# A change to a kernel

A Trainium2 kernel in raw Bass. Each change is traced through the code before it is run; then its result is given, and at the end why.

## The inputs

From the reference program:

~~~python
kernel_name = 'mk_seq_postln_d2_jaxref_r8_9a7290'
~~~

The reference program's inputs, by name, type and shape:

~~~text
L0_attn_hidden_states: float32 [8, 512, 128]
L0_attn_Wq: float32 [128, 1024]
L0_attn_Wk: float32 [128, 1024]
L0_attn_Wv: float32 [128, 1024]
L0_attn_Wo: float32 [1024, 128]
L0_attn_rel_bias_table: float32 [32, 16]
L0_ffn_gate_W: float32 [128, 8]
L0_ffn_gate_b: float32 [8]
L0_ffn_W1: float32 [8, 128, 256]
L0_ffn_b1: float32 [8, 256]
L0_ffn_W2: float32 [8, 256, 128]
L0_ffn_b2: float32 [8, 128]
L0_ffn_ln_gamma: float32 [128]
L0_ffn_ln_beta: float32 [128]
L1_attn_qkv_w: float32 [128, 384]
L1_attn_qkv_b: float32 [384]
L1_attn_qn_scale: float32 [8]
L1_attn_qn_bias: float32 [8]
L1_attn_kn_scale: float32 [8]
L1_attn_kn_bias: float32 [8]
L1_attn_ttt_gate: float32 [128, 512]
L1_attn_ttt_val: float32 [128, 512]
L1_attn_ttt_proj: float32 [512, 128]
L1_attn_proj_w: float32 [128, 128]
L1_attn_proj_b: float32 [128]
L1_ffn_norm_weight: float32 [128]
L1_ffn_router_weight: float32 [16, 128]
L1_ffn_router_bias: float32 [16]
L1_ffn_fc1_weight: float32 [16, 512, 128]
L1_ffn_fc1_bias: float32 [16, 512]
L1_ffn_fc2_weight: float32 [16, 128, 512]
L1_ffn_fc2_bias: float32 [16, 128]
~~~

## The kernel

This version passes the check below. Parts that the changes do not touch are left out, as marked.

~~~python
from contextlib import ExitStack
import math
import numpy as np
import concourse.bass as bass
from concourse import mybir
from concourse.alu_op_type import AluOpType as ALU
F32 = mybir.dt.float32
F32R = mybir.dt.float32r
BF16 = mybir.dt.bfloat16
I32 = mybir.dt.int32
U32 = mybir.dt.uint32
ACT = mybir.ActivationFunctionType
AX = mybir.AxisListType
P = 128
D = 128
BATCH, SEQ = 8, 512
# ... lines 17 to 32 left out
class Core:
# ... lines 34 to 37 left out
    def sem(self, name):
        self.n += 1
        self.semaphores.append(self.nc.alloc_semaphore(f"{name}_{self.n}"))
        return self.semaphores[-1]
# ... lines 42 to 45 left out
    def sb(self, stack, name, shape, dt=F32):
        self.n += 1
        return stack.enter_context(self.nc.sbuf_tensor(f"{name}_{self.n}", shape, dt))
    def ps(self, stack, name, shape, dt=F32):
        self.n += 1
        return stack.enter_context(self.nc.psum_tensor(f"{name}_{self.n}", shape, dt))
# ... lines 52 to 70 left out
        block = st.enter_context(nc.Block())
# ... lines 72 to 90 left out
        def _(pool):
            pool.memset(ident[:, :], 0.0).then_inc(zeroed, 1)
            pool.wait_ge(zeroed, 1)
            pool.affine_select(out=ident[:, :], in_=ident[:, :], compare_op=ALU.not_equal, fill=1.0,
                               base=0, pattern=[[-1, P]], channel_multiplier=1).then_inc(ident_ready, 1)
            pool.wait_ge(wv_hi_ready, 1)
            pool.tensor_tensor(wv_lo[:, :], wv[:, :], wv_hi[:, :].bitcast(F32), ALU.subtract)
# ... lines 98 to 131 left out
        def _(act):
            act.wait_ge(line_done, 1)
            for c in range(2):
                act.copy(line[:, c * SEQ:(c + 1) * SEQ], flat(x_ps[c][0:HEADS, :, :])).then_inc(line_copied, 1)
            for r in range(PAIRS):
                act.wait_ge(fold_done, r + 1)
                for a in range(2):
                    act.activation(g_hi[:, 2 * r + a, :], folded[r % 2][a][:, 0, :], ACT.Copy, scale=scale).then_inc(g_hi_ready, 1)
                act.wait_ge(x_turned, r + 1)
                act.copy(xT_hi[:, r * SEQ:(r + 1) * SEQ], flat(x_ps[r % 2][:, :, :])).then_inc(x_hi_ready, 1)
            act.wait_ge(wv_in, 16)
            act.copy(wv_hi[:, :], wv[:, :]).then_inc(wv_hi_ready, 1)
# ... lines 144 to 167 left out
        block = st.enter_context(nc.Block())
        @block.tensor
        def _(pe):
            for c in range(CHUNKS):
                if c >= 4:
                    pe.wait_ge(by_act if c % 2 == 0 else by_dve, (c - 4) // 2 + 1)
                for j in range(4):
                    mm = pe.transpose(bank[c % 4][:, j, :], src[:, 4 * c + j, :], ident[:, :])
                mm.then_inc(turn_done, 1)
        @block.scalar
        def _(act):
            for c in range(0, CHUNKS, 2):
                act.wait_ge(turn_done, c + 1)
                act.copy(dst[:, c * 512:(c + 1) * 512], bank[c % 4][:, :, :].rearrange("p a b -> p (a b)")).then_inc(by_act, 1)
        @block.vector
        def _(dve):
            for c in range(1, CHUNKS, 2):
                dve.wait_ge(turn_done, c + 1)
                dve.tensor_copy(dst[:, c * 512:(c + 1) * 512], bank[c % 4][:, :, :].rearrange("p a b -> p (a b)")).then_inc(by_dve, 1)
# ... lines 187 to 192 left out
        block = st.enter_context(nc.Block())
        @block.tensor
        def _(pe):
            for c in range(CHUNKS):
                if c >= 4:
                    pe.wait_ge(lo_ready, c - 3)
                for j in range(4):
                    mm = pe.transpose(bank[c % 4][:, j, :], src[:, 4 * c + j, :], ident[:, :])
                mm.then_inc(turn_done, 1)
        @block.scalar
        def _(act):
            for c in range(CHUNKS):
                act.wait_ge(turn_done, c + 1)
                act.copy(hi[:, c * 512:(c + 1) * 512], flat(bank[c % 4][:, :, :])).then_inc(hi_ready, 1)
        @block.vector
        def _(dve):
            for c in range(CHUNKS):
                dve.wait_ge(hi_ready, c + 1)
                dve.tensor_tensor(lo[:, c * 512:(c + 1) * 512], flat(bank[c % 4][:, :, :]), hi[:, c * 512:(c + 1) * 512].bitcast(F32),
                                  ALU.subtract).then_inc(lo_ready, 1)
PASSES = ((0, 0), (0, 1), (1, 0))
def attention(core, keep):
    nc = core.nc
    x, ident, wo, bias = (keep[k] for k in ("x", "ident", "wo", "bias"))
    xT, g, wv = keep["xT_parts"], keep["g_parts"], keep["wv_parts"]
    QT = SEQ // P
    ITEMS, PAIRS = HEADS * BATCH, HEADS // 2
    GROUP = 4
    GW = GROUP * D_KV
    with ExitStack() as st:
# ... lines 223 to 226 left out
        val = two("val", [P, QT, 2 * GW], F32R)
# ... lines 228 to 237 left out
        block = st.enter_context(nc.Block())
# ... lines 239 to 247 left out
        after = lambda n, k: not isinstance(n, int) or n >= k
# ... lines 249 to 445 left out
def layernorm(core, src, dst, after=None):
    nc = core.nc
    GROUPS, G = 4, TILES // 4
    with ExitStack() as st:
# ... lines 450 to 452 left out
        summed, meaned, centred, squared, var_ready, var_eps, std_ready, inv_ready, scaled, finished = (core.sem("ln_" + n) for n in (
            "summed", "meaned", "centred", "squared", "var_ready", "var_eps", "std_ready", "inv_ready", "scaled", "finished"))
        block = st.enter_context(nc.Block())
# ... lines 456 to 481 left out
        def _(act):
            for g in range(GROUPS):
                act.wait_ge(centred, g + 1)
                if g >= 2:
                    act.wait_ge(var_ready, g - 1)
                act.activation(sq[g % 2][:, :, :], dst[:, tiles[g], :], ACT.Square).then_inc(squared, 1)
            act.wait_ge(var_eps, 1)
            act.activation(std[:, :], var[:, :], ACT.Sqrt).then_inc(std_ready, 1)
        @block.gpsimd
        def _(pool):
# ... lines 492 to 494 left out
            pool.wait_ge(inv_ready, 1)
            for g in range(1, GROUPS, 2):
                pool.wait_ge(squared, g + 1)
# ... lines 498 to 512 left out
def flat(ap):
    return ap.rearrange("p a b -> p (a b)")
E_0, H_0 = 8, 256
def gates_0(core, ins, keep):
    nc = core.nc
    xT, hot, top = keep["xT"], keep["hot"], keep["top"]
    with ExitStack() as st:
# ... lines 520 to 524 left out
        logits_done, did, exp_done, rank_ready = (core.sem(n) for n in ("logits_done", "did", "exp_done", "rank_ready"))
        block = st.enter_context(nc.Block())
# ... lines 527 to 529 left out
        def _(pool):
            pool.iota(rank[:, :], pattern=[[-1, E_0]], base=E_0, channel_multiplier=0,
                      allow_small_or_imprecise_dtypes=True).then_inc(rank_ready, 1)
        @block.tensor
        def _(pe):
            pe.wait_ge(g_in, 32)
            for k in range(TILES):
                mm = pe.matmul(logit_ps[:, k, :], xT[:, k * P:(k + 1) * P], gw[:, :], start=True, stop=True)
            mm.then_inc(logits_done, 1)
        @block.scalar
        def _(act):
            act.wait_ge(did, 3)
            act.activation(w[:, :, :], w[:, :, :], ACT.Exp).then_inc(exp_done, 1)
# ... lines 543 to 568 left out
SLOT_GROUPS = (N_TOK + E_0 * (PAIR * P - 1)) // (PAIR * P) + 1
SLOT_TILES = PAIR * SLOT_GROUPS
def places_0(core, keep):
# ... lines 572 to 574 left out
    with ExitStack() as st:
        ones, before = core.sb(st, "ones", [P, P]), core.sb(st, "before", [P, P])
# ... lines 577 to 588 left out
        ones_ready, const_ready, counted, did, tiled, weighed, turned_back = (core.sem(n) for n in (
            "ones_ready", "const_ready", "counted", "did", "tiled", "weighed", "turned_back"))
        block = st.enter_context(nc.Block())
# ... lines 592 to 626 left out
        def _(dve):
# ... lines 628 to 657 left out
            for i in range(R):
                then(dve.tensor_tensor(in_tile[i][:, :, :], high[:, i, :].unsqueeze(2).to_broadcast([P, TILES, S]),
                                       tile_no[:, :].unsqueeze(1).to_broadcast([P, TILES, S]), ALU.is_equal))
                dve.tensor_tensor(in_lane[i][:, :, :], low[:, i, :].unsqueeze(2).to_broadcast([P, TILES, P]),
                                  lane[:, :].unsqueeze(1).to_broadcast([P, TILES, P]), ALU.is_equal).then_inc(tiled, 1)
# ... lines 663 to 676 left out
def experts_0(core, keep, i):
# ... lines 678 to 682 left out
    G, F, RING = PAIR, H_0 // P, 4
    GROUPS = SLOT_GROUPS
    with ExitStack() as st:
# ... lines 686 to 693 left out
        (one_ready, ids_ready, x_turned, x_ready, rest_ready, h_done, hs_ready, h_turned, hT_ready, y_done, y_ready, row_ready) = (core.sem(n) for n in names)
        gathered, sent = [core.sem(f"gathered{j}") for j in range(RING)], [core.sem(f"sent{j}") for j in range(RING)]
        block = st.enter_context(nc.Block())
# ... lines 697 to 730 left out
        def _(pe):
            if i == 0:
                pe.wait_ge(keep["w_in"], 96)
# ... lines 734 to 773 left out
        def _(act):
            def step(n, p):
                if live(n):
# ... lines 777 to 779 left out
                    act.copy(flat(xgT[p % 2][:, :, :]), x_ps[p % 2][:, 0:G * P]).then_inc(x_ready, 1)
                    if again(n, RING):
                        act.wait_ge(row_ready, n - RING + 1)
                    act.copy(rest[p][:, :, :], xg[p][:, :, IN_W - D:]).then_inc(rest_ready, 1)
# ... lines 784 to 791 left out
        def _(dve):
            if i == 0:
                dve.wait_ge(keep["w_in"], 96)
            def step(n, p):
                m, q = n - 1, (p - 1) % 2
                if live(m):
# ... lines 798 to 801 left out
                    dve.tensor_tensor(hs[q][:, :, :], h_ps[q][:, :].rearrange("p (g h) -> p g h", g=G),
                                      b1[:, bass.ds(e, 1), :].to_broadcast([P, G, H_0]), ALU.add).then_inc(hs_ready, 1)
                m, q, r = n - 3, (p - 1) % 2, (p - 3) % RING
                if live(m):
# ... lines 806 to 809 left out
                    dve.tensor_tensor(y[q][:, :, :], y_ps[q][:, 0:G * D].rearrange("p (g d) -> p g d", g=G),
                                      b2[:, bass.ds(e, 1), :].to_broadcast([P, G, D]), ALU.add).then_inc(y_ready, 1)
# ... lines 812 to 823 left out
        def _(sp):
            def step(n, p):
                m, r = n - 3, (p - 3) % RING
                if live(m):
                    sp.wait_ge(row_ready, m + 1)
                    sp.dma_start(result.rearrange("(j p) w -> p j w", p=P)[:, bass.ds(G * m, G), :], row[r][:, :, :]).then_inc(sent[r], 16)
            run(sp, step)
            for r in range(RING):
                sp.wait_ge(sent[r], 16 * (GROUPS // RING))
def finish_0(core, keep, gamma, beta):
    nc = core.nc
    x = keep["x"]
    GROUPS, G = 4, TILES // 4
    with ExitStack() as st:
# ... lines 838 to 841 left out
        did, finished = core.sem("fdid"), core.sem("finished")
        fetched = [core.sem(f"fetched{g}") for g in range(GROUPS)]
        centred, squared, var_ready, rooted, inv_ready = ([core.sem(f"{n}{i}") for i in range(2)] for n in (
            "fcentred", "fsquared", "fvar_ready", "frooted", "finv_ready"))
        block = st.enter_context(nc.Block())
        tiles = [slice(g * G, (g + 1) * G) for g in range(GROUPS)]
        by_token = lambda v, g: v[:, tiles[g]].unsqueeze(2).to_broadcast([P, G, D])
        along = lambda v, n: v[:, :].unsqueeze(1).to_broadcast([P, n, D])
        @block.gpsimd
        def _(pool):
            for t in range(TILES):
                pool.indirect_dma_start(out=f[:, t, :], out_offset=None, in_=keep["last_rows"],
                                        in_offset=bass.IndirectOffsetOnAxis(ap=keep["home"][:, t:t + 1], axis=0)).then_inc(fetched[t // G], 16)
        @block.vector
        def _(dve):
# ... lines 857 to 866 left out
            def variance(k, g):
                dve.wait_ge(squared[k], g + 1)
                then(dve.tensor_reduce(var[k][:, tiles[g]], sq[k][:, :, :], AX.X, ALU.add))
                dve.tensor_scalar(var[k][:, tiles[g]], var[k][:, tiles[g]], 1.0 / D, LN_EPS, ALU.mult, ALU.add).then_inc(var_ready[k], 1)
            def invert(k, g):
                dve.wait_ge(rooted[k], g + 1)
                dve.reciprocal(inv[k][:, tiles[g]], std[k][:, tiles[g]]).then_inc(inv_ready[k], 1)
            then(dve.tensor_tensor(plus[:, :, :], x[:, :, :], along(beta, TILES), ALU.add))
            for g in range(GROUPS + 1):
                if g < GROUPS:
# ... lines 877 to 880 left out
                if g < GROUPS:
# ... lines 882 to 884 left out
                if g < GROUPS:
                    invert(0, g)
                    dve.wait_ge(inv_ready[0], g + 1)
# ... lines 888 to 892 left out
        def _(act):
            def square(k, g):
# ... lines 895 to 897 left out
                act.activation(sq[k][:, :, :], f[:, tiles[g], :], ACT.Square).then_inc(squared[k], 1)
            def root(k, g):
                act.wait_ge(var_ready[k], g + 1)
                act.activation(std[k][:, tiles[g]], var[k][:, tiles[g]], ACT.Sqrt).then_inc(rooted[k], 1)
            for g in range(GROUPS + 1):
                if g < GROUPS:
# ... lines 904 to 906 left out
                if g < GROUPS:
                    root(0, g)
                if g >= 1:
                    act.wait_ge(inv_ready[1], g)
                    for t in range((g - 1) * G, g * G):
                        act.activation(x[:, t, :], f[:, t, :], ACT.Copy, scale=inv[1][:, t:t + 1]).then_inc(finished, 1)
                if g < GROUPS:
                    square(1, g)
            act.wait_ge(finished, TILES)
def ffn_0(core, ins, keep):
# ... lines 917 to 921 left out
    with ExitStack() as st:
# ... lines 923 to 929 left out
        keep["w_in"], keep["x_out"] = w_in, x_out = core.sem("w_in"), core.sem("x_out")
        keep["gw"], keep["gb"], keep["g_in"] = gw, gb, g_in = core.sb(st, "gw", [P, E_0]), core.sb(st, "gb", [P, E_0]), core.sem("g_in")
        with ExitStack() as ph:
            block = ph.enter_context(nc.Block())
            @block.sync
            def _(sp):
                sp.dma_start(gw[:, :], ins["L0_ffn_gate_W"]).then_inc(g_in, 16)
                sp.dma_start(gb[:, :], ins["L0_ffn_gate_b"].partition_broadcast(P)).then_inc(g_in, 16)
                sp.dma_start(keep["x_rows"].rearrange("(t p) d -> p t d", p=P), x[:, :, :]).then_inc(x_out, 16)
                sp.dma_start(w1[:, :, :], ins["L0_ffn_W1"].rearrange("e d h -> d e h")).then_inc(w_in, 16)
                sp.dma_start(w2[:, :, :], ins["L0_ffn_W2"].rearrange("e (f p) d -> p (e f) d", p=P)).then_inc(w_in, 16)
                sp.dma_start(flat(b1[:, :, :]), ins["L0_ffn_b1"].rearrange("e h -> (e h)").partition_broadcast(P)).then_inc(w_in, 16)
                sp.dma_start(flat(b2[:, :, :]), ins["L0_ffn_b2"].rearrange("e d -> (e d)").partition_broadcast(P)).then_inc(w_in, 16)
                sp.dma_start(gamma[:, :], ins["L0_ffn_ln_gamma"].partition_broadcast(P)).then_inc(w_in, 16)
                sp.dma_start(beta[:, :], ins["L0_ffn_ln_beta"].partition_broadcast(P)).then_inc(w_in, 16)
        with ExitStack() as ph:
            keep["hot"] = core.sb(ph, "hot", [P, 2, TILES, E_0])
            keep["top"] = core.sb(ph, "top", [P, 2, TILES])
            transpose_tokens(core, x, keep["xT"], keep["ident"])
            gates_0(core, ins, keep)
            places_0(core, keep)
        experts_0(core, keep, 0)
        experts_0(core, keep, 1)
        finish_0(core, keep, gamma, beta)
TTT_HEADS, HD = 16, 8
HID = 512
HC = HID // P
NS_A, NS_B, NS_C, NS_ITERS = 3.4445, -4.775, 2.0315, 5
LR, TTT_STEPS = 0.1, 2
def qkv(core, ins, keep):
    nc = core.nc
# ... lines 961 to 976 stand in the diff
            heads = qk[:, group(g), :].rearrange("p t (h d) -> p (t h) d", d=HD)
            wide = lambda v: v[:, group(g), :].rearrange("p t h -> p (t h)").unsqueeze(2).to_broadcast([P, G * 2 * TTT_HEADS, HD])
            eng.wait_ge(inv_ready, g + 1)
            eng.tensor_tensor(heads, heads, wide(inv), ALU.mult).then_inc(did, 1)
# ... lines 981 to 999 stand in the diff
            for g in range(GROUPS + 2):
# ... lines 1001 to 1008 stand in the diff
                    dve.tensor_scalar(norm[:, group(k), :], norm[:, group(k), :], 1e-6, None, ALU.add).then_inc(eps_done, 1)
                    dve.wait_ge(eps_done, k + 1)
                    dve.reciprocal(inv[:, group(k), :], norm[:, group(k), :]).then_inc(inv_ready, 1)
                k = g - 1
                if 0 <= k < GROUPS:
                    dve.wait_ge(squared, k + 1)
                    dve.tensor_reduce(norm[:, group(k), :], sq[k % 2][:, :, :].rearrange("p t (h d) -> p t h d", d=HD),
                                      AX.X, ALU.add).then_inc(summed, 1)
                k = g - 2
                if k >= 0 and k % 2 == 0:
                    dve.wait_ge(laid, 4)
                    finish(dve, k, did_a)
        @block.scalar
        def _(act):
            for g in range(GROUPS + 1):
                if g < GROUPS:
                    act.wait_ge(biased, G * (g + 1))
# ... lines 1026 to 1031 stand in the diff
        @block.gpsimd
        def _(pool):
            pool.wait_ge(p_in, 96)
            for i, wide in enumerate((scale, shift, scale, shift)):
# ... lines 1036 to 1042 stand in the diff
    qk, v, kT, ident = (keep[k] for k in ("qk", "v", "k_parts", "ident"))
    wp = keep["proj"]
    dwg_ps, dwv_ps, dwp_ps = grad_ps
    RING = 4
    with ExitStack() as st:
        sb = lambda name, shape: [core.sb(st, f"{name}{i}", shape) for i in range(2)]
        parts = lambda name, shape: [core.sb(st, f"{name}_{half}", shape, F32R) for half in ("hi", "lo")]
        kTs, ks = [parts(f"kTs{i}", [P, P]) for i in range(2)], sb("ks", [P, D])
        wg, wv, wpT = (parts(n, [P, HID]) for n in ("wg", "wv", "wpT"))
        sg, vc, c1 = (sb(n, [P, HID]) for n in ("sg", "vc", "c1"))
        s, h, w = ([core.sb(st, f"{n}{i}", [P, HID]) for i in range(RING)] for n in "shw")
        hT, dp, dpT, du, dv = sb("hT", [P, HC, P]), sb("dp", [P, D]), [parts(f"dpT{i}", [P, P]) for i in range(2)], sb("du", [P, HID]), sb("dv", [P, HID])
        u_ps, v_ps, hT_ps, dh_ps = (core.ps(st, n, [P, HID]) for n in ("u_ps", "v_ps", "hT_ps", "dh_ps"))
        pred_ps = core.ps(st, "pred_ps", [P, 2, D])
        names = ("kT_staged", "k_staged", "u_done", "v_done", "sg_ready", "v_copied", "s_ready", "h_ready", "c_ready", "slope_ready", "w_ready",
                 "h_turned", "hT_ready", "pred_done", "dp_ready", "dp_turned", "dpT_ready", "dh_done", "du_ready", "dv_ready",
                 "dwp_done", "dwg_done", "dwv_done", "dpT_hi", "w_hi", "w_lo")
        (kT_staged, k_staged, u_done, v_done, sg_ready, v_copied, s_ready, h_ready, c_ready, slope_ready, w_ready,
         h_turned, hT_ready, pred_done, dp_ready, dp_turned, dpT_ready, dh_done, du_ready, dv_ready,
         dwp_done, dwg_done, dwv_done, dpT_hi, w_hi, w_lo) = (core.sem(n) for n in names)
        block = st.enter_context(nc.Block())
# ... lines 1064 to 1067 left out
        def _(pool):
            def step(n, r):
                p = r % 2
                if live(n):
                    if again(n):
                        pool.wait_ge(v_done, n - 1)
# ... lines 1074 to 1076 left out
                if live(l):
                    if again(l):
                        pool.wait_ge(dwv_done, l - 1)
                    pool.tensor_copy(ks[p][:, :], qk[:, bass.ds(l, 1), D:2 * D].rearrange("p a d -> p (a d)")).then_inc(k_staged, 1)
                if live(n):
                    pool.wait_ge(slope_ready, n + 1)
                    pool.wait_ge(v_copied, n + 1)
# ... lines 1084 to 1087 left out
        trained = list(zip((keep["gate"], keep["val"], keep["projT"]), (wg, wv, wpT)))
        @block.tensor
        def _(pe):
            pe.wait_ge(w_lo, len(trained))
            def three_passes(to, left, right):
                for k, (i, j) in enumerate(PASSES):
                    mm = pe.matmul(to, left[i][:, :], right[j][:, :], start=(k == 0), stop=(k == 2))
                return mm
            def step(n, r):
# ... lines 1097 to 1101 left out
                if live(n):
                    pe.wait_ge(kT_staged, 2 * (n + 1))
                    if again(n, 1):
                        pe.wait_ge(s_ready, n)
                        pe.wait_ge(v_copied, n)
                    three_passes(u_ps[:, :], kTs[p], wg).then_inc(u_done, 1)
                    three_passes(v_ps[:, :], kTs[p], wv).then_inc(v_done, 1)
# ... lines 1109 to 1141 left out
        def _(act):
            for whole, (hi, _) in trained:
                act.copy(hi[:, :], whole[:, :]).then_inc(w_hi, 1)
            def step(n, r):
                p, q = r % 2, 1 - r % 2
                m, l = n - 1, n - 2
                if live(l):
# ... lines 1149 to 1151 left out
                    act.copy(dpT[p][0][:, :], pred_ps[:, 1, :]).then_inc(dpT_hi, 1)
                if live(n):
# ... lines 1154 to 1157 left out
                    act.wait_ge(v_done, n + 1)
                    if again(n):
                        act.wait_ge(w_ready, n - 1)
                    act.copy(vc[p][:, :], v_ps[:, :]).then_inc(v_copied, 1)
                if live(m):
# ... lines 1163 to 1165 left out
                    act.copy(hT[q][:, :, :].rearrange("p a b -> p (a b)"), hT_ps[:, :]).then_inc(hT_ready, 1)
            run(act, step)
        @block.vector
        def _(dve):
            for k, (whole, (hi, lo)) in enumerate(trained):
                dve.wait_ge(w_hi, k + 1)
                dve.tensor_tensor(lo[:, :], whole[:, :], hi[:, :].bitcast(F32), ALU.subtract).then_inc(w_lo, 1)
            def step(n, r):
# ... lines 1174 to 1196 left out
                if live(n):
                    dve.wait_ge(v_copied, n + 1)
# ... lines 1199 to 1206 left out
def newton_schulz(core, keep, grad_ps):
    nc = core.nc
    ident, ones = keep["ident"], keep["ones"]
    theta = [(keep["gate"], None), (keep["val"], None), (keep["projT"], keep["proj"])]
    grad_scale = 2.0 / (N_TOK * D)
    M = 3
    with ExitStack() as st:
# ... lines 1214 to 1219 left out
        xT_ps = [core.ps(st, f"xT_ps{m}", [P, HC, P]) for m in range(M)]
        x_ps = [flat(g[:, :, :]) if len(g.shape) == 3 else g[:, :] for g in grad_ps]
        copied, squared, totals, rooted, inv_ready, scaled, turned, x_ready, xT_ready = (core.sem(n) for n in (
            "copied", "squared", "totals", "rooted", "inv_ready", "scaled", "turned", "x_ready", "xT_ready"))
        a_done, a_copied, b_half, aa_done, b_ready, bx_done, bxT_done, updated, const_ready, eps_done = (core.sem(n) for n in (
            "a_done", "a_copied", "b_half", "aa_done", "b_ready", "bx_done", "bxT_done", "updated", "const_ready", "eps_done"))
        block = st.enter_context(nc.Block())
# ... lines 1227 to 1229 left out
        def _(act):
            for m in range(M):
                act.activation(first[m], x_ps[m], ACT.Copy, scale=grad_scale).then_inc(copied, 1)
            for m in range(M):
                act.wait_ge(copied, m + 1)
                if m:
                    act.wait_ge(squared, m)
                act.activation(sq[:, :], first[m], ACT.Square, accum_out=part[:, m:m + 1]).then_inc(squared, 1)
            act.wait_ge(totals, 1)
            act.activation(norm[:, :], xT_ps[0][:, 0, 0:M], ACT.Sqrt).then_inc(rooted, 1)
            def rounds(r):
                for m in range(M):
                    act.wait_ge(a_done, M * r + m + 1)
                    act.copy(A[m][:, :], xT_ps[m][:, 0, :]).then_inc(a_copied, 1)
                for m in range(M):
                    act.wait_ge(bxT_done, M * r + m + 1)
                    act.copy(X[m][:, :], x_ps[m]).then_inc(x_ready, 1)
# ... lines 1247 to 1249 left out
        def _(dve):
            dve.tensor_scalar(a_ident[:, :], ident[:, :], NS_A, None, ALU.mult).then_inc(const_ready, 1)
            dve.wait_ge(rooted, 1)
            dve.tensor_scalar(norm[:, :], norm[:, :], 1e-7, None, ALU.add).then_inc(eps_done, 1)
            dve.wait_ge(eps_done, 1)
            dve.reciprocal(inv[:, :], norm[:, :]).then_inc(inv_ready, 1)
            dve.wait_ge(inv_ready, 1)
            dve.wait_ge(squared, M)
            for m in range(M):
                dve.tensor_scalar(first[m], first[m], inv[:, m:m + 1], None, ALU.mult).then_inc(scaled, 1)
            for m in range(M):
                dve.wait_ge(turned, m + 1)
                dve.tensor_copy(second[m], flat(xT_ps[m][:, :, :])).then_inc(xT_ready, 1)
            def rounds(r):
# ... lines 1264 to 1270 left out
                for m in range(M):
                    dve.wait_ge(bxT_done, M * r + m + 1)
                    dve.tensor_copy(flat(XT[m][:, :, :]), flat(xT_ps[m][:, :, :])).then_inc(xT_ready, 1)
# ... lines 1274 to 1277 left out
            for m, (w, wT) in enumerate(theta):
                dve.scalar_tensor_tensor(w[:, :], X[m][:, :], -LR, w[:, :], ALU.mult, ALU.add).then_inc(updated, 1)
                if wT is not None:
                    dve.scalar_tensor_tensor(flat(wT[:, :, :]), flat(XT[m][:, :, :]), -LR, flat(wT[:, :, :]), ALU.mult, ALU.add).then_inc(updated, 1)
            dve.wait_ge(updated, M + 1)
        @block.tensor
        def _(pe):
            pe.wait_ge(squared, M)
# ... lines 1286 to 1312 left out
def ttt_output(core, ins, keep):
    nc = core.nc
    x, qT, wpT = (keep[k] for k in ("x", "q_parts", "projT"))
    with ExitStack() as st:
# ... lines 1317 to 1319 left out
        w_hi, w_lo = core.sem("ow_hi"), core.sem("ow_lo")
        trained = [(keep["gate"], wg), (keep["val"], wv)]
        sg, s = ([core.sb(st, f"{n}{i}", [P, SEQ]) for i in range(2)] for n in ("osg", "os"))
        hT = [core.sb(st, f"ohT{i}", [P, HC, SEQ]) for i in range(2)]
        u_ps = [core.ps(st, f"ou_ps{i}", [P, SEQ]) for i in range(3)]
        v_ps = [core.ps(st, f"ov_ps{i}", [P, SEQ]) for i in range(3)]
        o_ps = [core.ps(st, f"oo_ps{i}", [P, 4, D]) for i in range(2)]
        p_in, fused, fuse_copied, biased, u_done, sg_ready, s_ready, h_ready, o_done, added = (core.sem(n) for n in (
            "p_in", "fused", "fuse_copied", "biased", "u_done", "sg_ready", "s_ready", "h_ready", "o_done", "added"))
        block = st.enter_context(nc.Block())
        @block.sync
        def _(sp):
            sp.dma_start(pw[:, :], ins["L1_attn_proj_w"]).then_inc(p_in, 16)
            sp.dma_start(pb[:, :], ins["L1_attn_proj_b"].partition_broadcast(P)).then_inc(p_in, 16)
        @block.gpsimd
        def _(pool):
            pool.wait_ge(p_in, 32)
            pool.tensor_tensor(x[:, :, :], x[:, :, :], pb[:, :].unsqueeze(1).to_broadcast([P, TILES, D]), ALU.add).then_inc(biased, 1)
        @block.tensor
        def _(pe):
            pe.wait_ge(p_in, 32)
# ... lines 1341 to 1345 left out
            def hidden(k, c):
# ... lines 1347 to 1350 left out
                for to, w in ((u_ps, wg), (v_ps, wv)):
                    for s, (i, j) in enumerate(PASSES):
# ... lines 1353 to 1370 left out
        def _(act):
            for whole, (hi, _) in trained:
                act.copy(hi[:, :], whole[:, :]).then_inc(w_hi, 1)
            act.wait_ge(fused, 1)
            act.copy(flat(wpp[:, :, :]), flat(o_ps[0][:, :, :])).then_inc(fuse_copied, 1)
# ... lines 1376 to 1385 left out
        def _(dve):
            for k, (whole, (hi, lo)) in enumerate(trained):
                dve.wait_ge(w_hi, k + 1)
                dve.tensor_tensor(lo[:, :], whole[:, :], hi[:, :].bitcast(F32), ALU.subtract).then_inc(w_lo, 1)
            def step(n, p):
                if not isinstance(n, int) or n < CHUNKS:
                    for c in range(HC):
# ... lines 1393 to 1395 left out
                            dve.wait_ge(h_ready, j - 1)
                        dve.tensor_tensor(s[c % 2][:, :], u_ps[c % 2][:, :], sg[c % 2][:, :], ALU.mult).then_inc(s_ready, 1)
                        dve.wait_ge(s_ready, j + 1)
                        if c == 0 and (not isinstance(n, int) or n >= 2):
                            dve.wait_ge(o_done, n - 1)
                        dve.tensor_tensor(hT[p][:, c, :], v_ps[c % 2][:, :], s[c % 2][:, :], ALU.mult).then_inc(h_ready, 1)
                if not isinstance(n, int) or n >= 1:
                    k = n - 1
                    if isinstance(k, int) and k == 0:
                        dve.wait_ge(biased, 1)
                    dve.wait_ge(o_done, k + 1)
                    rows = x[:, bass.ds(4 * k, 4), :]
                    dve.tensor_tensor(rows, rows, o_ps[1 - p][:, :, :], ALU.add).then_inc(added, 1)
            steps(dve, step, CHUNKS, 1, 4)
def ttt_layer(core, ins, keep):
    nc = core.nc
    with ExitStack() as st:
        keep["gate"], keep["val"], keep["projT"] = (core.sb(st, n, [P, HID]) for n in ("gate", "valw", "projT"))
        keep["proj"] = core.sb(st, "proj", [P, HC, D])
# ... lines 1415 to 1431 stand in the diff
            @block.tensor
            def _(pe):
                pe.wait_ge(w_in, 48)
                for c in range(HC):
                    mm = pe.transpose(bank[:, c * P:(c + 1) * P], keep["proj"][:, c, :], keep["ident"][:, :])
                mm.then_inc(proj_turned, 1)
            @block.vector
            def _(dve):
                dve.wait_ge(proj_turned, 1)
                dve.tensor_copy(keep["projT"][:, :], bank[:, :]).then_inc(proj_copied, 1)
        turned = [core.sb(st, f"turned_{half}", [P, N_TOK], F32R) for half in ("hi", "lo")]
        keep["k_parts"] = keep["q_parts"] = turned
        transpose_parts(core, keep["qk"][:, :, D:2 * D], turned, keep["ident"])
        for _ in range(TTT_STEPS):
            with ExitStack() as ph:
                grad_ps = (core.ps(ph, "dwg_ps", [P, HID]), core.ps(ph, "dwv_ps", [P, HID]), core.ps(ph, "dwp_ps", [P, HC, D]))
                ttt_grads(core, keep, grad_ps)
                newton_schulz(core, keep, grad_ps)
            core.end_of_phase()
        transpose_parts(core, keep["qk"][:, :, 0:D], turned, keep["ident"])
# ... lines 1452 to 1456 left out
HALVES = CAP // P
RING = 4
ROW_W = D + E_1
ACC_W = D + 4
def route_1(core, ins, keep):
    nc = core.nc
    x, xT, rows, by_expert, ident = (keep[k] for k in ("x", "xT", "rows", "by_expert", "ident"))
    with ExitStack() as st:
# ... lines 1465 to 1468 left out
        r_in, squared, summed, did, rooted, by_pool = (core.sem(n) for n in ("r_in", "squared", "summed", "did", "rooted", "by_pool"))
        with ExitStack() as ph:
            block = ph.enter_context(nc.Block())
            G = TILES // 4
            group = lambda g: slice(g * G, (g + 1) * G)
            @block.sync
            def _(sp):
                sp.dma_start(nw[:, :], ins["L1_ffn_norm_weight"].partition_broadcast(P)).then_inc(r_in, 16)
            @block.scalar
            def _(act):
                for g in range(4):
                    if g >= 2:
                        act.wait_ge(summed, g - 1)
                    act.activation(sq[g % 2][:, :, :], x[:, group(g), :], ACT.Square).then_inc(squared, 1)
                act.wait_ge(did, 1)
                act.activation(ms[:, :], ms[:, :], ACT.Sqrt).then_inc(rooted, 1)
            def scale(eng, groups, did, n):
                for g in groups:
                    eng.tensor_tensor(xn[:, group(g), :], x[:, group(g), :], inv[:, group(g)].unsqueeze(2).to_broadcast([P, G, D]), ALU.mult).then_inc(did, 1)
                    n += 1
                    eng.wait_ge(did, n)
                    eng.tensor_tensor(xn[:, group(g), :], xn[:, group(g), :], nw[:, :].unsqueeze(1).to_broadcast([P, G, D]), ALU.mult).then_inc(did, 1)
                    n += 1
                    eng.wait_ge(did, n)
                    eng.tensor_copy(rows[:, group(g), 0:D], xn[:, group(g), :])
            @block.vector
            def _(dve):
                for g in range(4):
                    dve.wait_ge(squared, g + 1)
                    dve.tensor_reduce(ms[:, group(g)], sq[g % 2][:, :, :], AX.X, ALU.add).then_inc(summed, 1)
                dve.wait_ge(summed, 4)
                dve.tensor_scalar(ms[:, :], ms[:, :], 1.0 / D, LN_EPS, ALU.mult, ALU.add).then_inc(did, 1)
                dve.wait_ge(rooted, 1)
                dve.reciprocal(inv[:, :], ms[:, :]).then_inc(did, 1)
                dve.wait_ge(did, 2)
                dve.wait_ge(r_in, 16)
                scale(dve, range(0, 2), did, 2)
            @block.gpsimd
            def _(pool):
                pool.wait_ge(did, 2)
                pool.wait_ge(r_in, 16)
                scale(pool, range(2, 4), by_pool, 0)
        transpose_tokens(core, xn, xT, ident)
# ... lines 1512 to 1516 left out
        turn_ps = core.ps(st, "turn_ps", [P, E_1])
        logit_ps = core.ps(st, "logit_ps", [P, TILES, E_1])
        wide_ps = [core.ps(st, f"wide_ps{i}", [E_1, SEQ]) for i in range(2)]
        w_in, turned, copied, logits_done, wide_done, wide_ready, spread, did2, exp_done = (core.sem(n) for n in (
            "w_in", "turned", "copied", "logits_done", "wide_done", "wide_ready", "spread", "did2", "exp_done"))
        block = st.enter_context(nc.Block())
        @block.sync
        def _(sp):
            sp.dma_start(rw[:, :], ins["L1_ffn_router_weight"]).then_inc(w_in, 16)
            sp.dma_start(rb[:, :], ins["L1_ffn_router_bias"].partition_broadcast(P)).then_inc(w_in, 16)
            sp.dma_start(rb_col[:, :], ins["L1_ffn_router_bias"].rearrange("(e a) -> e a", a=1)).then_inc(w_in, 16)
            for c in range(CHUNKS):
                sp.wait_ge(wide_ready, c + 1)
                sp.dma_start(by_expert[c * E_1:(c + 1) * E_1, :], wide[:, c, :]).then_inc(spread, 16)
            sp.wait_ge(spread, 16 * CHUNKS)
        @block.tensor
        def _(pe):
            pe.wait_ge(w_in, 48)
            pe.transpose(turn_ps[:, :], rw[:, :], ident[0:E_1, 0:E_1]).then_inc(turned, 1)
            pe.wait_ge(copied, 1)
            for k in range(TILES):
                mm = pe.matmul(logit_ps[:, k, :], xT[:, k * P:(k + 1) * P], rwT[:, :], start=True, stop=True)
            mm.then_inc(logits_done, 1)
            for c in range(CHUNKS):
                if c >= 2:
                    pe.wait_ge(wide_ready, c - 1)
                pe.matmul(wide_ps[c % 2][:, :], rwT[:, :], xT[:, c * SEQ:(c + 1) * SEQ], start=True, stop=True).then_inc(wide_done, 1)
        @block.scalar
        def _(act):
            act.wait_ge(turned, 1)
            act.copy(rwT[:, :], turn_ps[:, :]).then_inc(copied, 1)
            for c in range(CHUNKS):
                act.wait_ge(wide_done, c + 1)
                act.activation(wide[:, c, :], wide_ps[c % 2][:, :], ACT.Identity, bias=rb_col[:, 0:1]).then_inc(wide_ready, 1)
            act.wait_ge(did2, 3)
            act.activation(w[:, :, :], w[:, :, :], ACT.Exp).then_inc(exp_done, 1)
        @block.vector
        def _(dve):
# ... lines 1555 to 1559 left out
            over = lambda v: v[:, :].unsqueeze(2).to_broadcast([P, TILES, E_1])
            dve.wait_ge(logits_done, 1)
            then(dve.tensor_tensor(w[:, :, :], logit_ps[:, :, :], rb[:, :].unsqueeze(1).to_broadcast([P, TILES, E_1]), ALU.add))
# ... lines 1563 to 1568 left out
def choose_1(core, keep):
# ... lines 1570 to 1572 left out
    with ExitStack() as st:
        i32 = lambda name, shape: core.sb(st, name, shape, I32)
        diff, same, before = i32("diff", [P, P]), core.sb(st, "same", [P, P]), core.sb(st, "before", [P, P])
# ... lines 1576 to 1579 left out
        sum_ps = core.ps(st, "sum_ps", [P, 4])
        consts, summed, did = (core.sem(n) for n in ("consts", "summed", "did"))
        FIRST, START, STEPS = 3, 8, 7
        with ExitStack() as ph:
            block = ph.enter_context(nc.Block())
            @block.gpsimd
            def _(pool):
                pool.iota(diff[:, :], pattern=[[-1, P]], base=P, channel_multiplier=1).then_inc(consts, 1)
            @block.vector
            def _(dve):
# ... lines 1590 to 1600 left out
                dve.wait_ge(summed, 1)
# ... lines 1602 to 1607 left out
                with dve.Fori(0, BITS) as r:
# ... lines 1609 to 1613 left out
                    dve.wait_ge(summed, r + 2)
# ... lines 1615 to 1621 left out
            def _(pe):
                pe.wait_ge(did, FIRST)
                pe.matmul(sum_ps[:, 0:1], same[:, :], count[:, :], start=True, stop=True).then_inc(summed, 1)
                with pe.Fori(0, BITS) as r:
                    pe.wait_ge(did, START + STEPS * r + 1)
                    pe.matmul(sum_ps[:, 0:1], same[:, :], count[:, :], start=True, stop=True).then_inc(summed, 1)
# ... lines 1628 to 1635 left out
        before_ready, sel_did, offs_done, turned, digits_ready = (core.sem(n) for n in ("before_ready", "sel_did", "offs_done", "turned", "digits_ready"))
        ones_ready = core.sem("ones_ready")
# ... lines 1638 to 1640 left out
            def _(pool):
                pool.affine_select(out=before[:, :], in_=same[:, :], compare_op=ALU.is_gt, fill=0.0, base=0,
                                   pattern=[[1, P]], channel_multiplier=-1).then_inc(before_ready, 1)
                pool.memset(ones[:, :], 1.0).then_inc(ones_ready, 1)
# ... lines 1645 to 1677 left out
            def _(pe):
                pe.wait_ge(before_ready, 1)
                pe.wait_ge(sel_did, 2)
                pe.matmul(sum_ps[:, 1:2], same[:, :], totals[:, 0:1], start=True, stop=True)
                pe.matmul(sum_ps[:, 2:3], before[:, :], totals[:, 1:2], start=True, stop=True).then_inc(offs_done, 1)
                pe.wait_ge(sel_did, 9)
                pe.matmul(sum_ps[:, 3:4], before[:, :], sel_total[:, :], start=True, stop=True).then_inc(offs_done, 1)
                for i, src in enumerate((hi, lo)):
                    pe.wait_ge(sel_did, 15 + i)
                    for c in range(4):
                        mm = pe.transpose(digit_ps[i][:, c, :], src[:, c * P:(c + 1) * P], ident[:, :])
                    mm.then_inc(turned, 1)
        G = 8
# ... lines 1691 to 1700 left out
        tables, h_ready, l_ready, weighed, part_done, slots_done, masks = (core.sem(n) for n in (
            "tables", "h_ready", "l_ready", "weighed", "part_done", "slots_done", "masks"))
        block = st.enter_context(nc.Block())
# ... lines 1704 to 1706 left out
        def _(pool):
            pool.iota(nums[:, :], pattern=[[1, 16]], base=0, channel_multiplier=0, allow_small_or_imprecise_dtypes=True).then_inc(tables, 1)
            pool.iota(token[:, :], pattern=[[P, TILES]], base=0, channel_multiplier=1, allow_small_or_imprecise_dtypes=True).then_inc(tables, 1)
            pool.iota(p_i[:, :], pattern=[[0, 16]], base=0, channel_multiplier=1).then_inc(tables, 1)
            pool.wait_ge(tables, 2)
            for r in range(ROUNDS):
                pool.wait_ge(l_ready, r + 1)
                ids = token[:, r * G:(r + 1) * G].unsqueeze(2).to_broadcast([P, G, E_1 * 16])
                rows = L[r % 2][:, :, :, :].rearrange("p t e n -> p t (e n)")
                pool.tensor_tensor(rows, rows, ids, ALU.mult).then_inc(weighed, 1)
# ... lines 1717 to 1762 left out
def experts_1(core, ins, keep):
# ... lines 1764 to 1766 left out
    with ExitStack() as st:
        sb = lambda name, shape, dt=F32: [core.sb(st, f"{name}{i}", shape, dt) for i in range(2)]
# ... lines 1769 to 1776 left out
        gate = sb("gate1", [P, HALVES])
# ... lines 1778 to 1785 left out
        (zeroed, acc_cleared, rows_out, b_in, b_turned, b_ready, pads, one_ready, w_in0, w_in1, w_turned, w1_ready, w2_ready,
         ids_ready, gate_ready, b1_ready, x_turned, x_ready, h_done, h_ready, y_done, y_ready, g_ready,
         scattered) = (core.sem(n) for n in names)
        w_in, gathered = (w_in0, w_in1), [core.sem(f"gathered{i}") for i in range(RING)]
        block = st.enter_context(nc.Block())
# ... lines 1791 to 1796 left out
        def _(sp):
            sp.dma_start(rows_dram.rearrange("(t p) w -> p t w", p=P), rows[:, :, :]).then_inc(rows_out, 16)
            sp.dma_start(b1_rows[:, :], ins["L1_ffn_fc1_bias"].rearrange("e (c p) -> (e c) p", p=P)).then_inc(b_in, 16)
            sp.dma_start(b2_row[:, :], ins["L1_ffn_fc2_bias"].rearrange("e d -> (e d)").unsqueeze(0)).then_inc(b_in, 16)
            def step(n, r):
                p = r % 2
                if live(n):
# ... lines 1804 to 1806 left out
                    sp.dma_start(w1[p][:, :, :], ins["L1_ffn_fc1_weight"][e, :, :].rearrange("e (c p) d -> p (e c) d", p=P)).then_inc(w_in[p], 16)
                    sp.dma_start(w2[p][:, :], ins["L1_ffn_fc2_weight"][e, :, :].rearrange("e d f -> d (e f)")).then_inc(w_in[p], 16)
# ... lines 1809 to 1852 left out
        def _(pe):
            pe.wait_ge(b_in, 32)
            pe.transpose(b_ps[:, :], b1_rows[:, :], ident[0:E_1 * FC, 0:E_1 * FC]).then_inc(b_turned, 1)
            def step(n, r):
                p, q = r % 2, 1 - r % 2
                m = n - 1
                if live(n):
                    pe.wait_ge(w_in[p], 32 * visits(n, p, 2))
# ... lines 1861 to 1899 left out
        def _(act):
            act.wait_ge(b_turned, 1)
            act.copy(b1_all[:, :], b_ps[:, :]).then_inc(b_ready, 1)
            def step(n, r):
                p = r % 2
                if live(n):
# ... lines 1906 to 1908 left out
                    act.copy(flat(w1T[p][:, :, :]), flat(w_ps[0][:, :, :])).then_inc(w1_ready, 1)
# ... lines 1910 to 1950 left out
        block = st.enter_context(nc.Block())
        @block.sync
        def _(sp):
            sp.dma_start(acc[:, :, :], acc_dram.rearrange("(t p) w -> p t w", p=P)).then_inc(acc_in, 16)
# ... lines 1955 to 1988 left out
        block = st.enter_context(nc.Block())
        @block.sync
        def _(sp):
            sp.dma_start(out.rearrange("b (t p) d -> p (b t) d", p=P), src[:, :, :]).then_inc(out_sent, 16)
            sp.wait_ge(out_sent, 16)
def build(nc, ins, out, stop="all"):
    core = Core(nc)
    with ExitStack() as st:
        keep = {
            "x": core.sb(st, "x", [P, TILES, D]),
            "ident": core.sb(st, "ident", [P, P]),
            "bias_line": nc.dram_tensor("bias_line", [HEADS, 2 * SEQ], F32, kind="Internal").ap(),
        }
# ... lines 2002 to 2011 left out
        keep["xT"] = core.sb(st, "xT", [P, N_TOK])
# ... lines 2013 to 2027 left out
    ins = {name: nc.dram_tensor(name, a.shape, mybir.dt.from_np(a.dtype), kind="ExternalInput").ap()
           for name, a in arrays.items()}
# ... lines 2030 to 2033 left out
~~~

## The check

Each version is built for the chip and then run in the instruction-level simulator with its race detector on. The run must end, and the outputs must be finite and agree with the reference within bounds. A version can fail by a data race, a semaphore race, a deadlock, NaN or inf, wrong values, a read of memory that it has not written, or a refusal by the build. The simulator fills memory that was never written with NaN and refuses most reads of bytes that still belong to an earlier tile.

## Change 1, to the kernel above

~~~diff
--- before.py
+++ after.py
@@ -961,16 +961,17 @@
     xT, qk, v = keep["xT"], keep["qk"], keep["v"]
     GROUPS, G = 8, TILES // 8
     with ExitStack() as st:
-        w, b = core.sb(st, "qkv_w", [P, 3 * D]), core.sb(st, "qkv_b", [P, 3 * D])
-        small = core.sb(st, "small", [P, 4, HD])
+        w, b, small, p_in = (keep[k] for k in ("qkv_w", "qkv_b", "small", "p_in"))
         scale, shift = core.sb(st, "scale", [P, 2 * D]), core.sb(st, "shift", [P, 2 * D])
         sq = [core.sb(st, f"sq{i}", [P, G, 2 * D]) for i in range(2)]
         norm = core.sb(st, "norm", [P, TILES, 2 * TTT_HEADS])
         inv = core.sb(st, "inv", [P, TILES, 2 * TTT_HEADS])
-        qkv_ps = [core.ps(st, f"qkv_ps{i}", [P, 3 * D]) for i in range(8)]
-        p_in, laid, mm_done, biased, squared, summed, rooted, did_a, did_b = (core.sem(n) for n in (
-            "p_in", "laid", "mm_done", "biased", "squared", "summed", "rooted", "did_a", "did_b"))
-        eps_done, inv_ready = core.sem("eps_done"), core.sem("inv_ready")
+        qk_ps = [core.ps(st, f"qk_ps{i}", [P, SEQ]) for i in range(6)]
+        v_ps = [core.ps(st, f"v_ps{i}", [P, SEQ]) for i in range(2)]
+        laid, mm_done, biased, squared, summed, rooted, did_a, did_b = (core.sem(n) for n in (
+            "laid", "mm_done", "biased", "squared", "summed", "rooted", "did_a", "did_b"))
+        eps_done, inv_ready, v_biased = (core.sem(n) for n in ("eps_done", "inv_ready", "v_biased"))
+        v_done, v_copied = core.sem("v_done"), core.sem("v_copied")
         block = st.enter_context(nc.Block())
         group = lambda g: slice(g * G, (g + 1) * G)
         def finish(eng, g, did):
@@ -981,19 +982,18 @@
             for k, (other, op) in enumerate(((scale, ALU.mult), (shift, ALU.add))):
                 eng.wait_ge(did, 3 * (g // 2) + k + 1)
                 eng.tensor_tensor(qk[:, group(g), :], qk[:, group(g), :], other[:, :].unsqueeze(1).to_broadcast([P, G, 2 * D]), op).then_inc(did, 1)
-        @block.sync
-        def _(sp):
-            sp.dma_start(w[:, :], ins["L1_attn_qkv_w"]).then_inc(p_in, 16)
-            sp.dma_start(b[:, :], ins["L1_attn_qkv_b"].partition_broadcast(P)).then_inc(p_in, 16)
-            for i, name in enumerate(("qn_scale", "qn_bias", "kn_scale", "kn_bias")):
-                sp.dma_start(small[:, i, :], ins["L1_attn_" + name].partition_broadcast(P)).then_inc(p_in, 16)
         @block.tensor
         def _(pe):
             pe.wait_ge(p_in, 96)
             for t in range(TILES):
-                if t >= 8:
-                    pe.wait_ge(biased, t - 7)
-                pe.matmul(qkv_ps[t % 8][:, :], xT[:, t * P:(t + 1) * P], w[:, :], start=True, stop=True).then_inc(mm_done, 1)
+                if t >= 6:
+                    pe.wait_ge(biased, t - 5)
+                pe.matmul(qk_ps[t % 6][:, 0:2 * D], xT[:, t * P:(t + 1) * P], w[:, 0:2 * D], start=True, stop=True).then_inc(mm_done, 1)
+                if t % 4 == 0 and t >= 8:
+                    pe.wait_ge(v_copied, t // 4 - 1)
+                mm = pe.matmul(v_ps[t // 4 % 2][:, t % 4 * D:(t % 4 + 1) * D], xT[:, t * P:(t + 1) * P], w[:, 2 * D:], start=True, stop=True)
+                if t % 4 == 3:
+                    mm.then_inc(v_done, 1)
         @block.vector
         def _(dve):
             dve.wait_ge(p_in, 96)
@@ -1001,8 +1001,7 @@
                 if g < GROUPS:
                     for t in range(G * g, G * g + G):
                         dve.wait_ge(mm_done, t + 1)
-                        dve.tensor_tensor(qk[:, t, :], qkv_ps[t % 8][:, 0:2 * D], b[:, 0:2 * D], ALU.add)
-                        dve.tensor_tensor(v[:, t, :], qkv_ps[t % 8][:, 2 * D:], b[:, 2 * D:], ALU.add).then_inc(biased, 1)
+                        dve.tensor_tensor(qk[:, t, :], qk_ps[t % 6][:, 0:2 * D], b[:, 0:2 * D], ALU.add).then_inc(biased, 1)
                 k = g - 2
                 if k >= 0:
                     dve.wait_ge(rooted, k + 1)
@@ -1026,6 +1025,9 @@
                     if g >= 2:
                         act.wait_ge(summed, g - 1)
                     act.activation(sq[g % 2][:, :, :], qk[:, group(g), :], ACT.Square).then_inc(squared, 1)
+                if g < GROUPS:
+                    act.wait_ge(v_done, g + 1)
+                    act.copy(flat(v[:, group(g), :]), v_ps[g % 2][:, :]).then_inc(v_copied, 1)
                 if g >= 1:
                     act.wait_ge(summed, g)
                     act.activation(norm[:, group(g - 1), :], norm[:, group(g - 1), :], ACT.Sqrt).then_inc(rooted, 1)
@@ -1036,7 +1038,13 @@
                 half = wide[:, (i // 2) * D:(i // 2 + 1) * D].rearrange("p (h d) -> p h d", d=HD)
                 pool.tensor_copy(half, small[:, i, :].unsqueeze(1).to_broadcast([P, TTT_HEADS, HD])).then_inc(laid, 1)
             pool.wait_ge(laid, 4)
-            for g in range(1, GROUPS, 2):
+            for g in range(GROUPS):
+                pool.wait_ge(v_copied, g + 1)
+                pool.tensor_tensor(v[:, group(g), :], v[:, group(g), :],
+                                   b[:, 2 * D:].unsqueeze(1).to_broadcast([P, G, D]), ALU.add).then_inc(v_biased, 1)
+                if g >= 4 and g % 2 == 0:
+                    finish(pool, g - 3, did_b)
+            for g in (GROUPS - 3, GROUPS - 1):
                 finish(pool, g, did_b)
 def ttt_grads(core, keep, grad_ps):
     nc = core.nc
@@ -1415,17 +1423,25 @@
         keep["qk"], keep["v"] = core.sb(st, "qk", [P, TILES, 2 * D]), core.sb(st, "v", [P, TILES, D])
         keep["ones"] = core.sb(st, "ones", [P, P])
         w_in, ones_ready, proj_turned, proj_copied = (core.sem(n) for n in ("w_in", "ones_ready", "proj_turned", "proj_copied"))
+        keep["qkv_w"], keep["qkv_b"] = core.sb(st, "qkv_w", [P, 3 * D]), core.sb(st, "qkv_b", [P, 3 * D])
+        keep["small"] = core.sb(st, "small", [P, 4, HD])
+        keep["p_in"] = p_in = core.sem("p_in")
+        with ExitStack() as ph:
+            block = ph.enter_context(nc.Block())
+            @block.sync
+            def _(sp):
+                sp.dma_start(keep["qkv_w"][:, :], ins["L1_attn_qkv_w"]).then_inc(p_in, 16)
+                sp.dma_start(keep["qkv_b"][:, :], ins["L1_attn_qkv_b"].partition_broadcast(P)).then_inc(p_in, 16)
+                for i, name in enumerate(("qn_scale", "qn_bias", "kn_scale", "kn_bias")):
+                    sp.dma_start(keep["small"][:, i, :], ins["L1_attn_" + name].partition_broadcast(P)).then_inc(p_in, 16)
+                sp.dma_start(keep["gate"][:, :], ins["L1_attn_ttt_gate"]).then_inc(w_in, 16)
+                sp.dma_start(keep["val"][:, :], ins["L1_attn_ttt_val"]).then_inc(w_in, 16)
+                sp.dma_start(keep["proj"][:, :, :], ins["L1_attn_ttt_proj"].rearrange("(c p) d -> p c d", p=P)).then_inc(w_in, 16)
         transpose_tokens(core, keep["x"], keep["xT"], keep["ident"])
         qkv(core, ins, keep)
         with ExitStack() as ph:
             bank = core.ps(ph, "bank", [P, HID])
             block = ph.enter_context(nc.Block())
-            @block.sync
-            def _(sp):
-                sp.dma_start(keep["gate"][:, :], ins["L1_attn_ttt_gate"]).then_inc(w_in, 16)
-                sp.dma_start(keep["val"][:, :], ins["L1_attn_ttt_val"]).then_inc(w_in, 16)
-                sp.dma_start(keep["proj"][:, :, :], ins["L1_attn_ttt_proj"].rearrange("(c p) d -> p c d", p=P)).then_inc(w_in, 16)
-                sp.wait_ge(w_in, 48)
             @block.gpsimd
             def _(pool):
                 pool.memset(keep["ones"][:, :], 1.0).then_inc(ones_ready, 1)
~~~

### Trace

1. The diff, hunk by hunk.
 - `qkv` setup: `w, b, small, p_in` now come from `keep`. The eight `qkv_ps` banks become six `qk_ps` and two `v_ps`, each `[P, SEQ]`. New semaphores are `v_biased`, `v_done` and `v_copied`.
 - Sync block of `qkv` removed. PE writes q/k to `qk_ps[t % 6]` and v to a quarter of `v_ps[t // 4 % 2]`.
 - DVE: only the q/k bias add remains, and it carries `biased`.
 - ACT: a copy of `v_ps[g % 2]` into `v`, with `v_copied`.
 - Pool: an in-place bias add on `v` for eight groups, with `finish` for odd groups interleaved.
 - `ttt_layer`: three long-lived tensors and `p_in`, plus a first block with nine DMAs. The later sync block and its `wait_ge(w_in, 48)` are removed.

2. PSUM size. `[P, SEQ]` fp32 is 512 * 4 = 2048 bytes, one bank. 6 + 2 = 8 banks, the whole PSUM, as with the eight old tensors. `qkv` is called before `bank` is allocated, so nothing in `ttt_layer` holds a bank then. It fits.

3. SBUF growth. `qkv_w` 1536, `qkv_b` 1536 and `small` 128 bytes now live through all of `ttt_layer`. The heaviest phase printed is `ttt_grads`: x 16, xT 16, weights 8, qk 32, v 16, turned 32, ident and ones 1, giving 121 KiB. Its own tensors are kTs 2, ks 1, weight parts 12, sg/vc/c1 12, s/h/w 24, hT 4, dp 1, dpT 2, du and dv 8, about 66 KiB. The sum is near 187 KiB plus 3.1, against about 208 KiB usable. Lines 2002 to 2011 are left out, but no printed total comes near the limit.

4. q/k ring. Does PE overwrite a bank before DVE reads it? At t=6 it waits `biased >= 1`, so tile 0 (bank 0) is read. At t=17, `biased >= 12`: tile 11, bank 5, is read. At t=31, `biased >= 26`: tile 25, bank 1, is read, and 31 % 6 = 1. DVE waits `mm_done >= t + 1`, incremented by the q/k matmul itself. The ring closes, bank conflicts included.

5. v ring. For t=0..3, columns 0:128, 128:256, 256:384 and 384:512 of `v_ps[0]` are written; t=3 increments `v_done`. The Trainium skill's TensorE page says matmuls complete in program order, so `v_done >= g + 1` covers all four. At t=8 PE waits `v_copied >= 1` before writing `v_ps[0]` again. At t=12 it waits for 2, at t=28 for 6: group 5, bank 1, as 28 // 4 % 2 = 1. Later tiles of a group are behind that wait on the PE queue. ACT reads a bank only after the group is whole, so PE never writes a bank under that read.

6. Do the four `start=True` matmuls in one bank damage each other? Each also has `stop=True` and no later accumulation. The Trainium skill's PSUM page says that `first_mm` clears bits and not data, so finished columns stay. Each output is 128 columns inside one bank; values are xT.T @ w[:, 256:384], the third part as before.

7. ACT copy. `flat(v[:, group(g), :])` is `[P, 512]`, contiguous, tiles 4g..4g+3 in order, the same layout as `v_ps[g % 2]`. ACT may read PSUM and write SBUF. Shape and group agree.

8. Can the in-order queues lock? ACT trip g waits `biased` 4(g+1), `summed` g-1, `v_done` g+1, `summed` g. DVE trip g needs `mm_done` to 4g+4, then `rooted` g-1, then `squared` g.
 - Start: PE runs tiles 0..5 and needs `biased` 1. DVE does tiles 0..3 in trip 0, then tiles 4.. in trip 1 with no other wait. ACT trip 0 squares and copies v 0 once `v_done` is 1, releasing PE at t=8.
 - Trip 1 of DVE ends with `squared >= 1` and `summed` 1. ACT trip 1 squares group 1, copies v 1 (t=7 needs `biased` 2), waits `summed` 1, roots group 0.
 - DVE trip 2 needs tiles 8..11: PE at t=8 needs the copy of group 0, done. Tile 8's q/k matmul stands before the v wait. Then `rooted` 1 comes from ACT trip 1.
 - Middle, g=5: PE at t=20 needs `v_copied` 4, from ACT trip 3, which needs `summed` 2 before its copy and, in the previous trip's root, `summed` 2; both come from DVE trip 2. DVE has finished it.
 - End: DVE trip 8 needs `rooted` 7, from ACT trip 7 after `v_done` 8 and `summed` 7. t=31 needs only `biased` 26, met in trip 6. ACT trip 8 roots group 7 on `summed` 8, from DVE trip 8; DVE trip 9 takes it.
 No cycle, because every wait reaches back to an earlier trip or to PE work already fed.

9. Does splitting `biased` from v leave ACT's square short of data? The increment is now on the qk add itself, so `biased >= 4(g+1)` covers exactly the tiles it reads. DVE no longer touches `v`.

10. Pool. After `laid >= 4` it waits `v_copied >= g + 1`, then adds `b[:, 2 * D:]` over `[P, G, D]`, all in SBUF. `b` is covered by Pool's own `wait_ge(p_in, 96)`. ACT is writing only other groups of `v` by then. No consumer of `v` exists inside the block; it is first read in `ttt_grads`, after this and other blocks end. `v_biased` has no waiter, like other trailing operations such as `wv_lo`, whose later use depends on the block end.

11. `finish` order. The wait is `3 * (g // 2) + k + 1`, so the groups must come as 1, 3, 5, 7. Loop g=4 gives 1, g=6 gives 3, and the tail `(GROUPS - 3, GROUPS - 1)` gives 5 and 7. `did_b` after each is 3, 6, 9, 12. Waits are 1,2; 4,5; 7,8; 10,11. Every odd group once, with the right counts. Pool holds up nobody, so its later start cannot block DVE, which takes the even groups with `did_a`.

12. Early DMAs. Are `w`, `b` and `small` landed before use? Six DMAs give `p_in` 96; PE, DVE and Pool each wait for 96, the full count that the DMA page asks for. ACT reads none of them. Destinations are allocated in `ttt_layer` and outlive the DMAs. `transpose_tokens` touches x, xT, ident and PSUM, so an in-flight load meets nothing there.

13. Removed `sp.wait_ge(w_in, 48)`. Who now covers `gate` and `val`, read by ACT in `ttt_grads` without a wait? PE still executes `pe.wait_ge(w_in, 48)` in the `bank` block, so the block cannot end before all three weights land. Only these three DMAs feed it. `proj` is read by PE after the same wait.

14. Could a semaphore clear fall between increments and waits? `core.end_of_phase()` is printed only after the gradient step. `qkv` shows none, and `ffn_0` already carries `w_in` across `transpose_tokens` to `experts_0`. Three more semaphores are a small growth; the full total cannot be formed from the printed lines.

15. Weighing. No fault was found. The riskiest new access is PE's rewrite of `v_ps` while ACT copies from it, closed by `pe.wait_ge(v_copied, t // 4 - 1)`; next is the move of the weight loads, closed by PE's `w_in` wait. The forecast is a pass, with residual doubt on the unseen allocation totals.

Verdict before the run: it passes the check (chance of passing: 93 in 100).

### Result

The version passed the check.

## Why change 1 passed

A near version was refused by the build:

~~~text
ValueError: I-9418 (InstTensorTensor): ins[0], tensor 'v_ps0_358', is in PSUM, which the Pool engine (nc.gpsimd) cannot read or write, and the compiler refuses it. Issue this instruction on nc.vector or nc.scalar, or give it a tensor in SBUF
  line 2029, in build: ttt_layer(core, ins, keep)
  line 1438, in ttt_layer: qkv(core, ins, keep)
  line 1031, in qkv: @block.gpsimd
  line 1040, in _: pool.tensor_tensor(v[:, group(g), :], v_ps[g % 2][:, :].rearrange("p (t d) -> p t d", d=D),
~~~

From that version to this one:

~~~diff
--- before.py
+++ after.py
@@ -972,5 +972,5 @@
             "laid", "mm_done", "biased", "squared", "summed", "rooted", "did_a", "did_b"))
         eps_done, inv_ready, v_biased = (core.sem(n) for n in ("eps_done", "inv_ready", "v_biased"))
-        v_done = core.sem("v_done")
+        v_done, v_copied = core.sem("v_done"), core.sem("v_copied")
         block = st.enter_context(nc.Block())
         group = lambda g: slice(g * G, (g + 1) * G)
@@ -991,5 +991,5 @@
                 pe.matmul(qk_ps[t % 6][:, 0:2 * D], xT[:, t * P:(t + 1) * P], w[:, 0:2 * D], start=True, stop=True).then_inc(mm_done, 1)
                 if t % 4 == 0 and t >= 8:
-                    pe.wait_ge(v_biased, t // 4 - 1)
+                    pe.wait_ge(v_copied, t // 4 - 1)
                 mm = pe.matmul(v_ps[t // 4 % 2][:, t % 4 * D:(t % 4 + 1) * D], xT[:, t * P:(t + 1) * P], w[:, 2 * D:], start=True, stop=True)
                 if t % 4 == 3:
@@ -1026,4 +1026,7 @@
                         act.wait_ge(summed, g - 1)
                     act.activation(sq[g % 2][:, :, :], qk[:, group(g), :], ACT.Square).then_inc(squared, 1)
+                if g < GROUPS:
+                    act.wait_ge(v_done, g + 1)
+                    act.copy(flat(v[:, group(g), :]), v_ps[g % 2][:, :]).then_inc(v_copied, 1)
                 if g >= 1:
                     act.wait_ge(summed, g)
@@ -1037,6 +1040,6 @@
             pool.wait_ge(laid, 4)
             for g in range(GROUPS):
-                pool.wait_ge(v_done, g + 1)
-                pool.tensor_tensor(v[:, group(g), :], v_ps[g % 2][:, :].rearrange("p (t d) -> p t d", d=D),
+                pool.wait_ge(v_copied, g + 1)
+                pool.tensor_tensor(v[:, group(g), :], v[:, group(g), :],
                                    b[:, 2 * D:].unsqueeze(1).to_broadcast([P, G, D]), ALU.add).then_inc(v_biased, 1)
                 if g >= 4 and g % 2 == 0:
~~~

The change puts the v products of four token tiles into one `v_ps` bank. Those sums must leave PSUM before Pool can add the bias. The line that keeps this right is `act.copy(flat(v[:, group(g), :]), v_ps[g % 2][:, :]).then_inc(v_copied, 1)`. ScalarE may read PSUM, and Pool then reads and writes only `v` and `b` in SBUF, after `pool.wait_ge(v_copied, g + 1)`.

The near version had no such copy. Its `pool.tensor_tensor` took `v_ps[g % 2]` as an input, and the build refused it: `ins[0]`, tensor `v_ps0_358`, "is in PSUM, which the Pool engine (nc.gpsimd) cannot read or write". The message and the Trainium skill's PSUM page state the same rule.

The copy also takes over the bank's release. PE waits `v_copied >= t // 4 - 1`: 1 at t=8, when group 0 has left bank 0, and 6 at t=28, when group 5 has left bank 1. The ring closes although ACT copies only after its square. At t=20 PE needs `v_copied` 4 from ACT trip 3. Before that copy ACT needs `summed` 2 from DVE trip 2, and `biased` 16 and `v_done` 4, which need no tile past 15. The near build stopped at the operand check, so its own release on `v_biased` was not run.

On a chip. No chip run of this version is shown, and a pass in the simulator leaves that open.

The trace in hindsight. The forecast was right. Steps 7 and 10 decided it: ACT reads the bank and Pool works only in SBUF. Steps 5 and 8 closed the reuse and the queue order. Recounted: 8 banks, `biased` 26 at t=31, `v_copied` 6 at t=28, Pool groups 1, 3, 5, 7 with waits up to 11, 121 plus 66 KiB. Two reasons are worded too widely, though their conclusions hold. Step 8 says that every wait reaches back to an earlier trip or to PE work already fed, but ACT trip g waits for `biased` 4(g+1) and `summed` g from DVE's trip of the same number; no cycle follows, because DVE trip g needs only ACT trip g-1. Step 11 says that Pool holds up nobody, but DVE waits for Pool's `laid` 4; Pool raises it before its group loop, so the later `finish` calls still cannot block DVE. The pass settles for the simulator and the build the doubts left in step 3 (lines left out, allocation totals), step 14 (unseen clears, semaphore total) and step 10, which relied on the block end to order Pool's last add before `ttt_grads`.

To carry over. When work on matmul results moves to Pool, check that each operand is in SBUF. If another engine copies the bank out first, check that PE's reuse wait counts that copy and that the copy's place in its queue closes no cycle.
